# A change to a kernel

A Trainium2 kernel in raw Bass. Each change is traced through the code before it is run; then its result is given, and at the end why.

## The inputs

From the reference program:

~~~python
kernel_name = 'mk_vit_tower_d1_tok_img1024_r4_007efb'
~~~

The reference program's inputs, by name, type and shape:

~~~text
x: float32 [64, 3, 96, 96]
L0_tok_W: float32 [256, 768]
L0_tok_b: float32 [256]
L0_attn_g1: float32 [256]
L0_attn_b1: float32 [256]
L0_attn_Wa: float32 [256, 256]
L0_attn_ba: float32 [256]
L0_attn_Wb: float32 [256, 256]
L0_attn_bb: float32 [256]
L0_attn_Wc: float32 [256, 256]
L0_attn_bc: float32 [256]
L0_attn_g2: float32 [256]
L0_attn_b2: float32 [256]
L0_attn_W1: float32 [256, 1024]
L0_attn_bm1: float32 [1024]
L0_attn_W2: float32 [1024, 256]
L0_attn_bm2: float32 [256]
L0_ffn_w_q: float32 [256, 2048]
L0_ffn_bn_gamma: float32 [2048]
L0_ffn_bn_beta: float32 [2048]
L0_ffn_keys: float32 [8, 64, 2, 128]
L0_ffn_down_embed: float32 [4096, 256]
L0_ffn_up_embed: float32 [4096, 256]
~~~

## The kernel

This version passes the check below. Parts that the changes do not touch are left out, as marked.

~~~python
from contextlib import ExitStack
import numpy as np
import concourse.bass as bass
from concourse import mybir
ALU = mybir.AluOpType
ACT = mybir.ActivationFunctionType
AX_X = mybir.AxisListType.X
F32 = mybir.dt.float32
F16 = mybir.dt.float16
U32 = mybir.dt.uint32
P = 128
IMAGES, SEQ, DIM, PATCH = 64, 36, 256, 768
TOKENS = IMAGES * SEQ
TILES = TOKENS // P
HALVES = 2
BT = 3
BLK = BT * P
BPH = TILES // HALVES // BT
HT = BT * BPH
DC = DIM // P
KC = PATCH // P
HID = 1024
HC = HID // P
HEADS, NKEYS, TOPK = 8, 64, 8
PH = 2 * HEADS
QC = PH * P
PICKS = HEADS * TOPK
EA, EB = 128, 32
GB = 2
GT = GB * P
NBLK = TOKENS // GT
TURN_FIRST, TURN_AT = 11, 5
UP_FIRST = EB - 4
BQ = EB // 2
PAIRS = P // 2
PCH = PAIRS // 2
W_SCALE = 2.0 ** 15
EPS = 1e-5
STEPS = [("Y", 0), ("Y", 1), ("tG", 0), ("Y", 2), ("tG", 1), ("G", 0), ("tG", 2), ("G", 1), ("C", 0),
         ("G", 2), ("tM", 0), ("C", 1), ("Ma", 0), ("tM", 1), ("C", 2), ("Mb", 0), ("Ma", 1), ("tM", 2),
         ("Mb", 1), ("tF", 0), ("Ma", 2), ("S", 0), ("R", 0), ("Mb", 2), ("tF", 1), ("R", 1), ("tF", 2),
         ("R", 2)]
ROW_STEPS = [("Y", 0), ("Y", 1), ("Y", 2), ("G", 0), ("C", 0), ("G", 1), ("C", 1), ("G", 2), ("C", 2),
             ("M", 0), ("M", 1), ("M", 2)]
def numbered(*kinds):
    order = [s for s in STEPS if s[0] in kinds]
    return {s: n for n, s in enumerate(order)}, len(order)
ROW_USE, ROW_USES = numbered("Y", "Mb", "S")
COL_USE, COL_USES = numbered("tG", "tM", "tF", "C")
COLS_USE, COLS_USES = numbered("tG", "tM")
FREE_USE, FREES = numbered("tF", "C")
OUT_USE = {}
_n = 0
for _s in STEPS:
    if _s[0] in ("G", "Ma"):
        OUT_USE[_s] = _n
        _n += 3 * DC if _s[0] == "G" else HC
OUT_USES = _n
OB = 3
LOOP_CHAIN = 42
TOPK_LINKS, HOT_LINKS = 12, 4
assert OUT_USES % OB == 0
def vit_tower_kernel(nc, t):
    ctx = ExitStack()
    with ctx:
        def sem(name):
            return ctx.enter_context(nc.semaphore(name))
        def sb(name, shape, dt=F32):
            return ctx.enter_context(nc.sbuf_tensor(name, shape, dt))
        ps = ctx.enter_context(nc.psum_tensor("ps", [P, 8, 512], F32))
        down_w = sb("down_w", [P, DC, EB, EA])
        ident = sb("ident", [P, P])
        row_exp = sb("row_exp", [P, PICKS])
        neg_half = sb("neg_half", [P, PH])
        ARENA = 38144
        arena = sb("arena", [P, ARENA])
        at = [0]
        def carve(*shape, dt=F32):
            n = int(np.prod(shape)) // (2 if dt == F16 else 1)
            v = arena[:, at[0]:at[0] + n]
            at[0] += n
            assert at[0] <= ARENA, at[0]
            if dt != F32:
                v = v.bitcast(dt)
            if len(shape) == 2:
                v = v.rearrange("p (a b) -> p a b", a=shape[0])
            elif len(shape) == 3:
                v = v.rearrange("p (a b c) -> p a b c", a=shape[0], b=shape[1])
            elif len(shape) == 4:
                v = v.rearrange("p (a b c d) -> p a b c d", a=shape[0], b=shape[1], c=shape[2])
            return v
# ... lines 92 to 101 left out
        resid = carve(BPH, BT, DIM)
# ... lines 103 to 107 left out
        feat = carve(BPH, DC, BLK)
# ... lines 109 to 122 left out
        at[0] = 0
        up_w = carve(EB, DIM)
        iota_a = carve(EA, PCH, dt=F16)
        assert at[0] <= acts_at
        at[0] = acts_at
        acts = carve(2, EB, GT)
        hot_a = carve(2, EA, PCH, dt=F16)
        hot_b_hi = carve(2, 2 * EB, PCH, dt=F16)
        hot_b_lo = carve(2, 2 * EB, PCH, dt=F16)
        sims = carve(PH * NKEYS)
        pair_sums = carve(HEADS, TOPK * TOPK)
        out_row = carve(2, DIM)
        res_row = carve(2, DIM)
        picked = sims[:, :].rearrange("p (n j) -> p n j", j=TOPK)
        feat2 = sb("feat2", [P, 2, DC, GT])
        w_sim = sb("w_sim", [P, DC, PH * NKEYS])
# ... lines 139 to 150 left out
        mean_c = sb("mean_c", [P, DC])
# ... lines 152 to 155 left out
        q_scale = sb("q_scale", [P, PH])
        q_shift = sb("q_shift", [P, PH])
        q_tmp = sb("q_tmp", [P, PH])
        iota8 = sb("iota8", [P, TOPK])
        spare = sb("spare", [P, 1])
        zero_w = sb("zero_w", [P, P])
        iota_row = sb("iota_row", [P, EA], F16)
# ... lines 163 to 178 left out
        def row_slot(j):
            return ps[:, j // 2, (j % 2) * DIM:(j % 2) * DIM + DIM]
        def back_slot(j):
            return ps[:, 2 + j // 2, (j % 2) * DIM:(j % 2) * DIM + DIM]
        def col_slot(c):
            return ps[:, 2 + c, 0:BLK]
        def out_slot(n):
            return ps[:, 4 + n % OB, 0:BLK]
        moments = ps[:, 7, :]
        folded = ps[:, 2:6, :].rearrange("p a b -> p (a b)")
# ... lines 189 to 192 left out
        s_bar = sem("barrier_tables_in")
        s_tab = sem("down_table_in")
        s_up = sem("up_table_in")
        s_first_patch = [sem(f"first_patches_in{j}") for j in range(BT)]
        s_gatew = sem("gate_weights_in")
        s_mlpw = sem("mlp_weights_in")
        s_qw = sem("query_weights_in")
# ... lines 200 to 218 left out
        s_first = sem("first_column_ready")
# ... lines 220 to 226 left out
        s_bact = sem("barrier_act")
        s_qvf = sem("query_moment_free")
        s_f2 = [sem("features2_in0"), sem("features2_in1")]
        s_res = [sem("resid_in0"), sem("resid_in1")]
        s_sim = sem("sims_ready")
        s_simf = sem("sims_free")
        s_d = sem("down_ready")
        s_a = sem("acts_ready")
# ... lines 235 to 245 left out
        s_st = [sem("stored0"), sem("stored1")]
        block = ctx.enter_context(nc.Block())
        @block.sync
        def _(sp):
# ... lines 250 to 255 left out
            sp.dma_start(w_mlp1, t["w_mlp1"]).then_inc(s_mlpw, 16)
            sp.dma_start(w_mlp2, t["w_mlp2"]).then_inc(s_mlpw, 16)
            sp.dma_start(w_q, t["w_q"]).then_inc(s_qw, 16)
            sp.dma_start(down_w[:, :, :, :], t["down"]).then_inc(s_tab, 16)
            for k in range(BPH):
                sp.wait_ge(s_row, BT * (ROW_USE["Y", k] + 1))
                if k == 0:
# ... lines 263 to 282 left out
            for k in range(BPH):
                sp.wait_ge(s_sp2[k], 16 * (HALVES + 1))
                sp.wait_ge(s_sp1[k], 16 * (HALVES + 1))
            for r in range(2):
                sp.dma_start(res_row[:, r], t["resid"][:, r, :]).then_inc(s_res[r], 16)
            def block2(i, par, last):
                for r in range(2):
                    T = 2 * i + r
                    sp.wait_ge(s_of, T + 3)
                    sp.dma_start(t["out"][:, bass.ds(T, 1) if not isinstance(T, int) else slice(T, T + 1), :],
                                 out_row[:, r:r + 1, :]).then_inc(s_st[r], 16)
                    if not last:
                        sp.dma_start(res_row[:, r:r + 1, :],
                                     t["resid"][:, bass.ds(T + 2, 1) if not isinstance(T, int) else slice(T + 2, T + 3), :]) \
                            .then_inc(s_res[r], 16)
            def load2(i, par):
                sp.wait_ge(s_d, 16 * (i - 1))
                off = i * GT
                sp.dma_start(feat2[:, par], t["feat"][:, :, bass.ds(off, GT) if not isinstance(i, int) else slice(off, off + GT)]) \
                    .then_inc(s_f2[par], 16)
            for i in range(2):
                sp.wait_ge(s_sim, GB * (i + 1))
# ... lines 305 to 311 left out
            for i in range(NBLK - 3, NBLK):
                block2(i, i % 2, i == NBLK - 1)
            for r in range(2):
                sp.wait_ge(s_st[r], 16 + 16 * NBLK)
        @block.gpsimd
        def _(pool):
            chain = [0]
            def link(ins):
                chain[0] += 1
                ins.then_inc(s_pool, 1)
                pool.wait_ge(s_pool, chain[0])
            link(pool.memset(ident[:, :], 0.0))
            pool.affine_select(out=ident[:, :], in_=ident[:, :], compare_op=ALU.not_equal, fill=1.0,
                               base=0, pattern=[[-1, P]], channel_multiplier=1).then_inc(s_const, 1)
            pool.memset(row_exp[:, :], float(np.exp(1.0))).then_inc(s_const, 1)
            pool.memset(neg_half[:, :], -0.5).then_inc(s_const, 1)
            pool.iota(iota8[:, :], pattern=[[1, TOPK]], base=0, channel_multiplier=0,
                      allow_small_or_imprecise_dtypes=True).then_inc(s_const, 1)
            pool.iota(iota_row[:, :], pattern=[[1, EA]], base=0, channel_multiplier=0,
                      allow_small_or_imprecise_dtypes=True).then_inc(s_const, 1)
            pool.wait_ge(s_const, 5)
            def rstd_step(n):
                pool.wait_ge(s_var, n)
                pool.tensor_tensor(rstd[:, :], var_eps[:, :], neg_half[:, 0:BT], ALU.pow).then_inc(s_rstd, 1)
            with pool.Fori(0, HALVES) as hf:
                nv = [0]
                per_v = 4 * BPH
                def rstd_next():
                    nv[0] += 1
                    rstd_step(hf * per_v + nv[0])
                def centre(k):
                    pool.wait_ge(s_xn, hf * BPH + k + 1)
                    if k == 0:
                        pool.wait_ge(s_rowf, (hf * ROW_USES + ROW_USE["S", 0] + 2) * BT)
                    pool.tensor_tensor(centred[:, k], normed[:, k],
                                       shift.unsqueeze(1).to_broadcast([P, BT, DIM]), ALU.subtract) \
                        .then_inc(s_cen, 1)
                for kind, k in ROW_STEPS:
                    if kind == "Y":
                        rstd_next()
                        rstd_next()
                    elif kind == "C":
                        rstd_next()
                        pool.wait_ge(s_h2, hf * BPH + k + 1)
                        a = resid[:, k]
                        pool.tensor_tensor(a, a, embed[:, k], ALU.add).then_inc(s_pool, 1)
                        pool.wait_ge(s_pool, hf * BPH + k + 1 + chain[0])
                        pool.tensor_tensor(a, a, mlp_bias.unsqueeze(1).to_broadcast([P, BT, DIM]), ALU.add) \
                            .then_inc(s_base, 1)
                    elif kind == "M":
                        if k == 2:
                            centre(0)
                            centre(1)
                        rstd_next()
                centre(2)
                assert nv[0] == per_v
            pool.wait_ge(s_b, 4)
            pool.tensor_tensor(q_scale[:, :], q_vare[:, :], neg_half[:, :], ALU.pow).then_inc(s_bpool, 1)
            def exps_step(T):
                pool.wait_ge(s_ex, T + 1)
                pool.tensor_tensor(exps[:, :], row_exp[:, :], exps_in[:, :], ALU.pow).then_inc(s_e, 1)
            with pool.Fori(0, TILES) as T:
                exps_step(T)
        @block.scalar
        def _(act):
            loads = [("tok_b", tok_bias), ("pos", pos_row), ("mlp_b2", mlp_bias)]
            for name, dst in loads:
                act.dma_start(dst, t[name].to_broadcast([P, DIM])).then_inc(s_bp, 16)
            for name, dst in [("col_par", col_par[:, :, :]), ("gate_b", gate_bias[:, :, :]),
                              ("mlp_b1", hid_bias[:, :]), ("bn_par", bn_par[:, :, :])]:
# ... lines 382 to 386 left out
            with act.Fori(0, HALVES) as hf:
                for kind, k in STEPS:
# ... lines 389 to 404 left out
                    elif kind == "Ma":
                        for n in range(HC):
                            act.wait_ge(s_out, hf * OUT_USES + OUT_USE[kind, k] + n + 1)
                            nc.scalar.activation(hidden[:, n, :], out_slot(OUT_USE[kind, k] + n), ACT.Gelu,
                                                 bias=hid_bias[:, n:n + 1]).then_inc(s_outf, 1)
                    elif kind == "tF":
                        act.wait_ge(s_col, hf * COL_USES + COL_USE[kind, k] + 1)
                        act.wait_ge(s_sp2[k], hf * 16 + 16)
                        for c in range(DC):
                            ins = nc.scalar.activation(feat[:, k, c, :], col_slot(c), ACT.Copy,
                                                       accum_out=sums[:, c, bass.ds(hf * BPH + k, 1)])
                        ins.then_inc(s_colf, 1)
                        if k == 0:
                            act.wait_ge(s_colf, hf * FREES + FREE_USE[kind, k] + 2)
                            nc.scalar.activation(first_col[:, bass.ds(hf, 1), :],
                                                 feat[:, 0, :, 0:1].rearrange("p c o -> p o c"),
                                                 ACT.Copy).then_inc(s_first, 1)
                    elif kind == "S":
                        act.wait_ge(s_row, (hf * ROW_USES + ROW_USE[kind, 0] + 1) * BT)
                        nc.scalar.activation(shift, row_slot(0), ACT.Copy).then_inc(s_rowf, BT)
            def copy_turned(T):
                act.wait_ge(s_v, T + 1)
                for m in range(2):
                    p0 = m * PAIRS
                    ins = nc.scalar.activation(
                        turned[p0:p0 + PAIRS, :, :],
                        ps[p0:p0 + PAIRS, 6, 0:3 * P].rearrange("p (c n) -> p c n", c=3)[:, :, p0:p0 + PAIRS],
                        ACT.Copy)
                ins.then_inc(s_tv, 1)
            def gelus(i, par, first, end):
                for q in range(first, end):
                    act.wait_ge(s_d, 16 * i + q + 1)
                    nc.scalar.activation(acts[:, par, 2 * q:2 * q + 2, :],
                                         ps[:, q % 2, :].rearrange("p (b n) -> p b n", b=2),
                                         ACT.Gelu_apprx_tanh).then_inc(s_a, 1)
            act.wait_ge(s_cen, HALVES * BPH)
            gelus(0, 0, 0, BQ)
            act.wait_ge(s_bpe, 2)
            nc.scalar.activation(w_sim[:, :, :].rearrange("p c n -> p (c n)"), folded, ACT.Copy).then_inc(s_bact, 1)
            for k in range(BPH):
                act.wait_ge(s_sp1[k], 16 * (HALVES + 1))
                act.wait_ge(s_sp2[k], 16 * (HALVES + 1))
            gelus(1, 1, 0, TURN_FIRST)
            copy_turned(0)
            gelus(1, 1, TURN_FIRST, BQ)
            copy_turned(1)
            gelus(2, 0, 0, TURN_AT)
            copy_turned(2)
            gelus(2, 0, TURN_AT, BQ // 2)
            def full_block(i, par, more):
                copy_turned(2 * i + 1)
                gelus(i + 1, 1 - par, BQ // 2, BQ // 2 + TURN_AT)
                copy_turned(2 * i + 2)
                gelus(i + 1, 1 - par, BQ // 2 + TURN_AT, BQ)
                if more:
                    gelus(i + 2, par, 0, BQ // 2)
            with act.Fori(1, NBLK - 2, 2) as i:
                for n in range(2):
                    full_block(i + n, 1 - n, True)
            full_block(NBLK - 2, 1, False)
            copy_turned(TILES - 1)
        @block.tensor
        def _(pe):
# ... lines 468 to 476 left out
                def cols_free(step):
                    order = [x for x in STEPS if x in COL_USE]
                    before = order[order.index(step) - 1]
                    if before in COLS_USE:
                        pe.wait_ge(s_colsb, hf * COLS_USES + COLS_USE[before] + 1)
                    elif step == order[0]:
                        pe.wait_ge(s_colf, hf * FREES + 1)
                    else:
                        pe.wait_ge(s_colf, hf * FREES + FREE_USE[before] + 2)
                def turn(src, kind, k, ready):
                    pe.wait_ge(ready, hf * BPH + k + 1)
                    cols_free((kind, k))
                    for c in range(DC):
                        for j in range(BT):
                            ins = nc.tensor.transpose(col_slot(c)[:, j * P:(j + 1) * P],
                                                      src[:, k, j, c * P:(c + 1) * P], ident[:, :])
                    ins.then_inc(s_col, 1)
                def rows_free(kind, k, j):
                    pe.wait_ge(s_rowf, (hf * ROW_USES + ROW_USE[kind, k]) * BT + max(j + 1, 2))
# ... lines 496 to 561 left out
            def down(i, par, first, end):
                for q in range(first, end):
                    pe.wait_ge(s_a, 16 * i + q + 1)
                    for b in range(2):
                        for c in range(DC):
                            ins = nc.tensor.matmul(ps[:, q % 2, b * GT:(b + 1) * GT], down_w[:, c, 2 * q + b, :],
                                                   feat2[:, par, c, :], start=(c == 0), stop=(c == DC - 1))
                    ins.then_inc(s_d, 1)
            pe.sem_inc(s_a, 2)
            pe.wait_ge(s_tab, 16)
            pe.wait_ge(s_rowf, (HALVES * ROW_USES + 1) * BT)
            pe.wait_ge(s_b, 2)
            for c in range(DC):
                ins = nc.tensor.matmul(back_slot(0)[:, c * P:(c + 1) * P], delta[:, c:c + 1].to_broadcast([P, P]),
                                       ident[:, :], start=True, stop=True)
            ins.then_inc(s_bpe, 1)
            pe.wait_ge(s_f2[0], 16)
            down(0, 0, 0, 4)
            pe.wait_ge(s_qw, 16)
            pe.wait_ge(s_b, 3)
            for h in range(PH):
# ... lines 583 to 585 left out
                    ins = nc.tensor.matmul(ps[:, 4 + h % OB, 0:DIM + 1], w_q[:, c, h * P:(h + 1) * P],
                                           cov[:, c, :], start=(c == 0), stop=(c == DC - 1))
                ins.then_inc(s_mom, 1)
            down(0, 0, 4, BQ)
            pe.wait_ge(s_b, 6)
            pe.wait_ge(s_bar, 32)
            for c in range(DC):
# ... lines 593 to 608 left out
            def sim(i, par, tiles):
                for r in tiles:
                    pe.wait_ge(s_simf, 2 * i + r + 1)
                    for n in range(2):
                        for c in range(DC):
                            ins = nc.tensor.matmul(ps[:, 4 + n, :], feat2[:, par, c, r * P:(r + 1) * P],
                                                   w_sim[:, c, n * 512:(n + 1) * 512],
                                                   start=(c == 0), stop=(c == DC - 1))
                    ins.then_inc(s_sim, 1)
            def turn_picks(i, r):
                pe.wait_ge(s_pk, 2 * i + r + 1)
                pe.wait_ge(s_vf, 2 * i + r + 1)
                for m in range(3):
                    ins = nc.tensor.transpose(ps[:, 6, m * P:(m + 1) * P],
                                              picks[:, r, m, :, :].rearrange("p a b -> p (a b)"), ident[:, :])
                ins.then_inc(s_v, 1)
            def spread(i, r, between=None):
                for ch in range(PAIRS // 8):
                    if ch % 4 == 0:
                        pe.wait_ge(s_oh, (2 * i + r) * 2 + ch // 4 + 1)
                    pe.wait_ge(s_gf, (2 * i + r) * 8 + ch + 1)
                    for p in range(8):
                        tt = (ch % 4) * 8 + p
                        o = ps[:, 2 + ch % 2, p * 2 * EB:(p + 1) * 2 * EB]
                        nc.tensor.matmul(o, hot_a[:, ch // 4, :, tt], hot_b_hi[:, ch // 4, :, tt],
                                         start=True, stop=False)
                        ins = nc.tensor.matmul(o, hot_a[:, ch // 4, :, tt], hot_b_lo[:, ch // 4, :, tt],
                                               start=False, stop=True)
                    ins.then_inc(s_g, 1)
                    if between and ch % 2:
                        up(*between, UP_FIRST + ch // 2, UP_FIRST + ch // 2 + 1)
            def up(i, par, r, first, end):
                if first == 0:
                    pe.wait_ge(s_gf, (2 * i + r) * 8 + 8 + 2)
                    pe.wait_ge(s_of, 2 * i + r + 2)
                for b in range(first, end):
                    ins = nc.tensor.matmul(ps[:, 7, r * DIM:(r + 1) * DIM], acts[:, par, b, r * P:(r + 1) * P],
                                           up_w[:, b, :], start=(b == 0), stop=(b == EB - 1))
                if end == EB:
                    ins.then_inc(s_o, 1)
            sim(0, 0, [0])
            pe.wait_ge(s_f2[1], 16)
            down(1, 1, 0, 1)
            sim(0, 0, [1])
            down(1, 1, 1, TURN_FIRST)
# ... lines 654 to 660 left out
            sim(1, 1, [0])
            up(0, 0, 1, 0, UP_FIRST)
            sim(1, 1, [1])
            pe.wait_ge(s_f2[0], 32)
            down(2, 0, 0, TURN_AT)
            turn_picks(1, 0)
            down(2, 0, TURN_AT, BQ // 2)
            def full_block(i, par, loads):
                other = 1 - par
                spread(i, 0, (i - 1, other, 1))
                turn_picks(i, 1)
                up(i, par, 0, 0, UP_FIRST)
                spread(i, 1, (i, par, 0))
                sim(i + 1, other, [0])
                up(i, par, 1, 0, UP_FIRST)
                sim(i + 1, other, [1])
                down(i + 1, other, BQ // 2, BQ // 2 + TURN_AT)
                turn_picks(i + 1, 0)
                down(i + 1, other, BQ // 2 + TURN_AT, BQ)
                if loads is not None:
                    pe.wait_ge(s_f2[par], loads)
                    down(i + 2, par, 0, BQ // 2)
            with pe.Fori(1, NBLK - 2, 2) as i:
                for n in range(2):
                    full_block(i + n, 1 - n, i * 8 + (24 if n == 0 else 40))
            full_block(NBLK - 2, 1, None)
            last = NBLK - 1
            spread(last, 0, (last - 1, 1, 1))
            turn_picks(last, 1)
# ... lines 690 to 693 left out
        def _(dve):
            V = nc.vector
            V.memset(zero_w[:, :], 0.0).then_inc(s_dve, 1)
            def take_wait():
                return V.memset(spare[:, :], 0.0)
            for k in range(BPH):
                dve.sem_inc(s_sp1[k], 16)
            for r in range(2):
                dve.sem_inc(s_st[r], 16)
            dve.wait_ge(s_bp, 48)
            V.tensor_tensor(tok_bias, tok_bias, pos_row, ALU.add).then_inc(s_b, 1)
            dve.wait_ge(s_b, 1)
            with dve.Fori(0, HALVES) as hf:
                n_chain = [0]
                n_var = [0]
                def link(ins):
                    n_chain[0] += 1
                    ins.then_inc(s_dve, 1)
                    dve.wait_ge(s_dve, hf * LOOP_CHAIN + 1 + n_chain[0])
                def norm(src, dst, done):
                    for j in range(BT):
                        ins = V.bn_stats(stats[:, j, :], src[:, j, :])
                    link(ins)
                    take_wait()
                    for j in range(BT):
                        ins = V.bn_aggr(mv[:, j, :], stats[:, j, :])
                    link(ins)
                    V.tensor_scalar(var_eps[:, :], mv[:, :, 1], EPS, None, ALU.add).then_inc(s_var, 1)
                    n_var[0] += 1
                    dve.wait_ge(s_rstd, hf * (4 * BPH) + n_var[0])
                    for j in range(BT):
                        ins = V.tensor_scalar(dst[:, j, :], src[:, j, :], mv[:, j, 0:1], rstd[:, j:j + 1],
                                              ALU.subtract, ALU.mult)
                    if done is None:
                        link(ins)
                    else:
                        ins.then_inc(done, 1)
                for kind, k in ROW_STEPS:
# ... lines 732 to 764 left out
                        dve.wait_ge(s_colf, hf * FREES + FREE_USE[kind, k] + 2)
                        norm(resid[:, k], normed[:, k], s_h2)
                    elif kind == "M":
                        dve.wait_ge(s_base, hf * BPH + k + 1)
                        for j in range(BT):
                            dve.wait_ge(s_row, (hf * ROW_USES + ROW_USE["Mb", k]) * BT + max(j + 1, 2))
                            V.tensor_tensor(embed[:, k, j, :], row_slot(j), resid[:, k, j, :], ALU.add) \
                                .then_inc(s_rowf, 1)
# ... lines 773 to 776 left out
            done = [1 + HALVES * LOOP_CHAIN]
            def link(ins):
                done[0] += 1
                ins.then_inc(s_dve, 1)
                dve.wait_ge(s_dve, done[0])
            dve.wait_ge(s_colf, HALVES * FREES + 1)
            link(V.tensor_reduce(mean_c[:, :], sums[:, :, :], AX_X, ALU.add))
            link(V.tensor_scalar(mean_c[:, :], mean_c[:, :], 1.0 / TOKENS, None, ALU.mult))
            V.tensor_tensor(delta[:, :], mean_c[:, :], first_col[:, 0, :], ALU.subtract).then_inc(s_b, 1)
            dve.wait_ge(s_b, 2)
            dve.wait_ge(s_bpe, 1)
            dve.wait_ge(s_mom, HALVES * BPH)
            for c in range(DC):
                ins = V.tensor_scalar(outer[:, c, :], back_slot(0), delta[:, c:c + 1], None, ALU.mult)
            link(ins)
            link(V.tensor_copy(cov[:, :, DIM], mean_c[:, :]))
            V.scalar_tensor_tensor(out=cov[:, :, 0:DIM], in0=moments.rearrange("p (c n) -> p c n", c=DC),
                                   scalar=1.0 / TOKENS, in1=outer, op0=ALU.mult, op1=ALU.subtract) \
                .then_inc(s_b, 1)
            dve.wait_ge(s_bar, 32)
            dve.wait_ge(s_par, 16 * 4)
            for h in range(PH):
                dve.wait_ge(s_mom, HALVES * BPH + h + 1)
                if h:
                    dve.wait_ge(s_qvf, h)
# ... lines 802 to 859 left out
            def experts(r, lk):
                key_x, key_y = keys_xy[:, 0, :], keys_xy[:, 1, :]
                lk(V.tensor_scalar(upper[:, :], key_y, float(EB), None, ALU.is_ge))
                V.scalar_tensor_tensor(out=picks[:, r, 0, :, :],
                                       in0=key_x.unsqueeze(1).to_broadcast([P, 2, PICKS]), scalar=2.0,
                                       in1=upper[:, :].unsqueeze(1).to_broadcast([P, 2, PICKS]),
                                       op0=ALU.mult, op1=ALU.add)
                lk(V.scalar_tensor_tensor(out=picks[:, r, 1, 0, :], in0=upper[:, :], scalar=-float(EB),
                                          in1=key_y, op0=ALU.mult, op1=ALU.add))
                V.tensor_scalar(picks[:, r, 1, 1, :], picks[:, r, 1, 0, :], float(EB), None, ALU.add)
            def weights(T, r, lk):
                dve.wait_ge(s_e, T + 1)
                e3 = exps[:, :].rearrange("p (h k) -> p h k", h=HEADS)
                lk(V.tensor_reduce(norm_z[:, :], e3, AX_X, ALU.add))
                lk(V.reciprocal(inv_z[:, :], norm_z[:, :]))
                for m in range(2):
                    ins = V.scalar_tensor_tensor(out=picks[:, r, 2, m, :].rearrange("p (h k) -> p h k", h=HEADS),
                                                 in0=e3, scalar=W_SCALE,
                                                 in1=inv_z[:, :].unsqueeze(2).to_broadcast([P, HEADS, TOPK]),
                                                 op0=ALU.mult, op1=ALU.mult)
                ins.then_inc(s_pk, 1)
# ... lines 881 to 898 left out
            def products(i, par, r):
                dve.wait_ge(s_a, 16 * i + 16 + 2)
                for ch in range(PAIRS // 8):
                    dve.wait_ge(s_g, (2 * i + r) * 8 + ch + 1)
                    a = acts[:, par, :, r * P:(r + 1) * P].rearrange("p b (m t) -> p m b t", m=2)[
                        :, :, :, ch * 8:(ch + 1) * 8]
                    g = ps[:, 2 + ch % 2, :].rearrange("p (t m b) -> p m b t", m=2, b=EB)
                    V.tensor_tensor(a, a, g, ALU.mult).then_inc(s_gf, 1)
            def final(i, r):
                T = 2 * i + r
                dve.wait_ge(s_o, T + 1)
                dve.wait_ge(s_res[r], 16 * i + 16)
                dve.wait_ge(s_st[r], 16 * i + 16)
                V.scalar_tensor_tensor(out=out_row[:, r, :], in0=ps[:, 7, r * DIM:(r + 1) * DIM],
                                       scalar=1.0 / W_SCALE, in1=res_row[:, r, :], op0=ALU.mult,
                                       op1=ALU.add).then_inc(s_of, 1)
            def linker(first):
                n = [0]
                def lk(ins):
                    n[0] += 1
                    ins.then_inc(s_dve, 1)
                    dve.wait_ge(s_dve, first + n[0])
                return lk, n
            lk, n = linker(start_chain)
            def choices(i, par, lk):
                top_keys(2 * i + 2, lk)
                top_pairs(lk)
                experts(0, lk)
                top_keys(2 * i + 3, lk)
                weights(2 * i + 2, 0, lk)
                top_pairs(lk)
                experts(1, lk)
                hots(2 * i + 2, lk)
                weights(2 * i + 3, 1, lk)
# ... lines 933 to 947 left out
            def full_block(i, par, lk):
                products(i, par, 0)
                final(i - 1, 1)
                hots(2 * i + 1, lk)
                products(i, par, 1)
                final(i, 0)
                choices(i, par, lk)
# ... lines 955 to 970 left out
def kernel(x, L0_tok_W, L0_tok_b, L0_attn_g1, L0_attn_b1, L0_attn_Wa, L0_attn_ba, L0_attn_Wb, L0_attn_bb,
# ... lines 972 to 975 left out
    def rows(w):
        w = np.asarray(w)
        return w.reshape(-1, P, w.shape[1]).transpose(1, 0, 2)
    def columns(v):
        return np.asarray(v).reshape(-1, P).T
# ... lines 981 to 987 left out
    arrays = {
# ... lines 989 to 1000 left out
        "w_q_t": rows(w_q.T),
        "bn_par": np.stack([columns(L0_ffn_bn_gamma), columns(L0_ffn_bn_beta)], axis=1),
        "keys_t": np.asarray(L0_ffn_keys).transpose(3, 2, 0, 1).reshape(P, PH, NKEYS),
        "down": np.asarray(L0_ffn_down_embed).T.reshape(DC, P, EA, EB).transpose(1, 0, 3, 2),
        "up": np.asarray(L0_ffn_up_embed).reshape(EA, EB, DIM),
    }
    arrays = {"in_" + k: np.ascontiguousarray(v) for k, v in arrays.items()}
    nc = bacc.Bacc("TRN2", target_bir_lowering=False, num_devices=1)
    t = {k[3:]: nc.dram_tensor(k, v.shape, mybir.dt.from_np(v.dtype), kind="ExternalInput").ap()
         for k, v in arrays.items()}
    t["resid"] = nc.dram_tensor("resid_dram", (P, TILES, DIM), F32, kind="Internal").ap()
    t["feat"] = nc.dram_tensor("feat_dram", (P, DC, TOKENS), F32, kind="Internal").ap()
    out = nc.dram_tensor("out", (TOKENS, DIM), F32, kind="ExternalOutput").ap()
# ... lines 1014 to 1018 left out
~~~

## The check

Each version is built for the chip and then run in the instruction-level simulator with its race detector on. The run must end, and the outputs must be finite and agree with the reference within bounds. A version can fail by a data race, a semaphore race, a deadlock, NaN or inf, wrong values, a read of memory that it has not written, or a refusal by the build. The simulator fills memory that was never written with NaN and refuses most reads of bytes that still belong to an earlier tile. The race detector takes semaphore waits and drains, with what follows from them, as order. Queue order serves between TensorE's matmuls and transposes, except in the row-tile case below; on another engine it does not order a compute instruction's write after an earlier compute instruction's read, whatever the distance. It also counts as data races, when nothing orders them, two engines on one PSUM bank and 32-partition quadrant, reads included; two matmuls from different row tiles of one tiling mode into one bank and quadrant; and two Pool instructions in which different Q7 cores both read or both write the same 16 partitions, the cores being counted from each operand's start partition. A wait on an engine's compute instruction covers its earlier compute instructions. Most reads of SBUF or PSUM bytes last written under another tensor's name are refused, padding included.

## Change 1, to the kernel above

~~~diff
--- before.py
+++ after.py
@@ -34,8 +34,10 @@
 BQ = EB // 2
 PAIRS = P // 2
 PCH = PAIRS // 2
+X_SCALE = 2.0 ** 11
 W_SCALE = 2.0 ** 15
 EPS = 1e-5
+EXPONENT = 0x7F800000
 STEPS = [("Y", 0), ("Y", 1), ("tG", 0), ("Y", 2), ("tG", 1), ("G", 0), ("tG", 2), ("G", 1), ("C", 0),
          ("G", 2), ("tM", 0), ("C", 1), ("Ma", 0), ("tM", 1), ("C", 2), ("Mb", 0), ("Ma", 1), ("tM", 2),
          ("Mb", 1), ("tF", 0), ("Ma", 2), ("S", 0), ("R", 0), ("Mb", 2), ("tF", 1), ("R", 1), ("tF", 2),
@@ -49,6 +51,7 @@
 COL_USE, COL_USES = numbered("tG", "tM", "tF", "C")
 COLS_USE, COLS_USES = numbered("tG", "tM")
 FREE_USE, FREES = numbered("tF", "C")
+PART_PRODUCTS = [(w, x, c) for c in range(DC) for w, x in ((0, 0), (0, 1), (1, 0))]
 OUT_USE = {}
 _n = 0
 for _s in STEPS:
@@ -68,11 +71,13 @@
         def sb(name, shape, dt=F32):
             return ctx.enter_context(nc.sbuf_tensor(name, shape, dt))
         ps = ctx.enter_context(nc.psum_tensor("ps", [P, 8, 512], F32))
-        down_w = sb("down_w", [P, DC, EB, EA])
+        down_w = sb("down_w", [P, EB + 1, DC * EA])
+        down_parts = down_w[:, :, :].rearrange("p b n -> p (b n)").bitcast(F16) \
+            .rearrange("p (b h n) -> p b h n", b=EB + 1, h=2)
         ident = sb("ident", [P, P])
         row_exp = sb("row_exp", [P, PICKS])
         neg_half = sb("neg_half", [P, PH])
-        ARENA = 38144
+        ARENA = 37888
         arena = sb("arena", [P, ARENA])
         at = [0]
         def carve(*shape, dt=F32):
@@ -123,6 +128,8 @@
         at[0] = 0
         up_w = carve(EB, DIM)
         iota_a = carve(EA, PCH, dt=F16)
+        feat_parts = [carve(2, DC * GT, dt=F16)]
+        res_row = [carve(DIM)]
         assert at[0] <= acts_at
         at[0] = acts_at
         acts = carve(2, EB, GT)
@@ -131,8 +138,8 @@
         hot_b_lo = carve(2, 2 * EB, PCH, dt=F16)
         sims = carve(PH * NKEYS)
         pair_sums = carve(HEADS, TOPK * TOPK)
-        out_row = carve(2, DIM)
-        res_row = carve(2, DIM)
+        feat_parts.append(carve(2, DC * GT, dt=F16))
+        res_row.append(carve(DIM))
         picked = sims[:, :].rearrange("p (n j) -> p n j", j=TOPK)
         feat2 = sb("feat2", [P, 2, DC, GT])
         w_sim = sb("w_sim", [P, DC, PH * NKEYS])
@@ -156,6 +163,13 @@
         q_scale = sb("q_scale", [P, PH])
         q_shift = sb("q_shift", [P, PH])
         q_tmp = sb("q_tmp", [P, PH])
+        table_max = sb("table_max", [P, HALVES])
+        row_max = sb("row_max", [P, 1])
+        all_max = sb("all_max", [P, 1])
+        power = sb("power", [P, 1], U32)
+        inverse = sb("inverse", [P, 1], U32)
+        table_scale = sb("table_scale", [P, 1])
+        act_scale = sb("act_scale", [P, 1])
         iota8 = sb("iota8", [P, TOPK])
         spare = sb("spare", [P, 1])
         zero_w = sb("zero_w", [P, P])
@@ -193,6 +207,12 @@
         s_bar = sem("barrier_tables_in")
         s_tab = sem("down_table_in")
         s_up = sem("up_table_in")
+        s_scale = sem("table_scale_ready")
+        s_scaled = sem("table_scaled")
+        s_thi = sem("table_first_parts_ready")
+        s_split = sem("table_parts_ready")
+        s_fhi = sem("feature_first_parts_ready")
+        s_fsplit = sem("feature_parts_ready")
         s_first_patch = [sem(f"first_patches_in{j}") for j in range(BT)]
         s_gatew = sem("gate_weights_in")
         s_mlpw = sem("mlp_weights_in")
@@ -256,7 +276,7 @@
             sp.dma_start(w_mlp1, t["w_mlp1"]).then_inc(s_mlpw, 16)
             sp.dma_start(w_mlp2, t["w_mlp2"]).then_inc(s_mlpw, 16)
             sp.dma_start(w_q, t["w_q"]).then_inc(s_qw, 16)
-            sp.dma_start(down_w[:, :, :, :], t["down"]).then_inc(s_tab, 16)
+            sp.dma_start(down_w[:, 1:EB + 1, :], t["down"]).then_inc(s_tab, 16)
             for k in range(BPH):
                 sp.wait_ge(s_row, BT * (ROW_USE["Y", k] + 1))
                 if k == 0:
@@ -284,15 +304,16 @@
                 sp.wait_ge(s_sp2[k], 16 * (HALVES + 1))
                 sp.wait_ge(s_sp1[k], 16 * (HALVES + 1))
             for r in range(2):
-                sp.dma_start(res_row[:, r], t["resid"][:, r, :]).then_inc(s_res[r], 16)
+                sp.dma_start(res_row[r], t["resid"][:, r, :]).then_inc(s_res[r], 16)
             def block2(i, par, last):
                 for r in range(2):
                     T = 2 * i + r
                     sp.wait_ge(s_of, T + 3)
                     sp.dma_start(t["out"][:, bass.ds(T, 1) if not isinstance(T, int) else slice(T, T + 1), :],
-                                 out_row[:, r:r + 1, :]).then_inc(s_st[r], 16)
+                                 res_row[r].unsqueeze(1)).then_inc(s_st[r], 16)
                     if not last:
-                        sp.dma_start(res_row[:, r:r + 1, :],
+                        sp.wait_ge(s_st[r], 16 * i + 16)
+                        sp.dma_start(res_row[r].unsqueeze(1),
                                      t["resid"][:, bass.ds(T + 2, 1) if not isinstance(T, int) else slice(T + 2, T + 3), :]) \
                             .then_inc(s_res[r], 16)
             def load2(i, par):
@@ -312,7 +333,7 @@
             for i in range(NBLK - 3, NBLK):
                 block2(i, i % 2, i == NBLK - 1)
             for r in range(2):
-                sp.wait_ge(s_st[r], 16 + 16 * NBLK)
+                sp.wait_ge(s_st[r], 16 * NBLK)
         @block.gpsimd
         def _(pool):
             chain = [0]
@@ -365,13 +386,45 @@
                         rstd_next()
                 centre(2)
                 assert nv[0] == per_v
+            def split_table(q):
+                pool.wait_ge(s_d, q + 1)
+                scaled = down_w[:, bass.ds(2 * q + 1, 2), :]
+                pool.tensor_scalar(scaled, scaled, table_scale[:, 0:1], None, ALU.mult).then_inc(s_scaled, 1)
+                pool.wait_ge(s_scaled, q + 1)
+                for n in range(2):
+                    b = q * 2 + n
+                    hi = down_parts[:, bass.ds(b, 1), 0, :]
+                    pool.tensor_copy(hi, down_w[:, bass.ds(b + 1, 1), :]).then_inc(s_thi, 1)
+                    pool.wait_ge(s_thi, b + 1)
+                    pool.tensor_tensor(down_parts[:, bass.ds(b, 1), 1, :], down_w[:, bass.ds(b + 1, 1), :], hi,
+                                       ALU.subtract).then_inc(s_split, 1)
+            pool.wait_ge(s_scale, 1)
+            with pool.Fori(0, 4) as q:
+                split_table(q)
             pool.wait_ge(s_b, 4)
             pool.tensor_tensor(q_scale[:, :], q_vare[:, :], neg_half[:, :], ALU.pow).then_inc(s_bpool, 1)
+            with pool.Fori(4, BQ) as q:
+                split_table(q)
             def exps_step(T):
                 pool.wait_ge(s_ex, T + 1)
                 pool.tensor_tensor(exps[:, :], row_exp[:, :], exps_in[:, :], ALU.pow).then_inc(s_e, 1)
-            with pool.Fori(0, TILES) as T:
-                exps_step(T)
+            def split_features(i, par):
+                pool.wait_ge(s_fhi, i)
+                pool.tensor_tensor(feat_parts[par][:, 1, :], feat2[:, par].rearrange("p c n -> p (c n)"),
+                                   feat_parts[par][:, 0, :], ALU.subtract).then_inc(s_fsplit, 1)
+            split_features(1, 1)
+            exps_step(0)
+            exps_step(1)
+            split_features(2, 0)
+            exps_step(2)
+            exps_step(3)
+            with pool.Fori(1, NBLK - 2, 2) as i:
+                for n in range(2):
+                    split_features(i + n + 2, 1 - n)
+                    exps_step(2 * (i + n) + 2)
+                    exps_step(2 * (i + n) + 3)
+            exps_step(TILES - 2)
+            exps_step(TILES - 1)
         @block.scalar
         def _(act):
             loads = [("tok_b", tok_bias), ("pos", pos_row), ("mlp_b2", mlp_bias)]
@@ -411,14 +464,14 @@
                         act.wait_ge(s_col, hf * COL_USES + COL_USE[kind, k] + 1)
                         act.wait_ge(s_sp2[k], hf * 16 + 16)
                         for c in range(DC):
-                            ins = nc.scalar.activation(feat[:, k, c, :], col_slot(c), ACT.Copy,
+                            ins = nc.scalar.activation(feat[:, k, c, :], col_slot(c), ACT.Copy, scale=X_SCALE,
                                                        accum_out=sums[:, c, bass.ds(hf * BPH + k, 1)])
                         ins.then_inc(s_colf, 1)
                         if k == 0:
                             act.wait_ge(s_colf, hf * FREES + FREE_USE[kind, k] + 2)
                             nc.scalar.activation(first_col[:, bass.ds(hf, 1), :],
                                                  feat[:, 0, :, 0:1].rearrange("p c o -> p o c"),
-                                                 ACT.Copy).then_inc(s_first, 1)
+                                                 ACT.Copy, scale=1.0 / X_SCALE).then_inc(s_first, 1)
                     elif kind == "S":
                         act.wait_ge(s_row, (hf * ROW_USES + ROW_USE[kind, 0] + 1) * BT)
                         nc.scalar.activation(shift, row_slot(0), ACT.Copy).then_inc(s_rowf, BT)
@@ -431,37 +484,48 @@
                         ps[p0:p0 + PAIRS, 6, 0:3 * P].rearrange("p (c n) -> p c n", c=3)[:, :, p0:p0 + PAIRS],
                         ACT.Copy)
                 ins.then_inc(s_tv, 1)
-            def gelus(i, par, first, end):
+            def split_features(i, par, loads):
+                act.wait_ge(s_f2[par], loads)
+                nc.scalar.activation(feat_parts[par][:, 0, :], feat2[:, par].rearrange("p c n -> p (c n)"),
+                                     ACT.Copy).then_inc(s_fhi, 1)
+            def gelus(i, par, first, end, scale):
                 for q in range(first, end):
                     act.wait_ge(s_d, 16 * i + q + 1)
                     nc.scalar.activation(acts[:, par, 2 * q:2 * q + 2, :],
                                          ps[:, q % 2, :].rearrange("p (b n) -> p b n", b=2),
-                                         ACT.Gelu_apprx_tanh).then_inc(s_a, 1)
+                                         ACT.Gelu_apprx_tanh, scale=scale).then_inc(s_a, 1)
             act.wait_ge(s_cen, HALVES * BPH)
-            gelus(0, 0, 0, BQ)
+            gelus(0, 0, 0, BQ, 1.0 / X_SCALE)
+            act.wait_ge(s_scale, 1)
             act.wait_ge(s_bpe, 2)
-            nc.scalar.activation(w_sim[:, :, :].rearrange("p c n -> p (c n)"), folded, ACT.Copy).then_inc(s_bact, 1)
+            nc.scalar.activation(w_sim[:, :, :].rearrange("p c n -> p (c n)"), folded, ACT.Copy,
+                                 scale=1.0 / X_SCALE).then_inc(s_bact, 1)
             for k in range(BPH):
                 act.wait_ge(s_sp1[k], 16 * (HALVES + 1))
                 act.wait_ge(s_sp2[k], 16 * (HALVES + 1))
-            gelus(1, 1, 0, TURN_FIRST)
+            split_features(1, 1, 16)
+            back = act_scale[:, 0:1]
+            gelus(1, 1, 0, TURN_FIRST, back)
             copy_turned(0)
-            gelus(1, 1, TURN_FIRST, BQ)
+            gelus(1, 1, TURN_FIRST, BQ, back)
+            split_features(2, 0, 32)
             copy_turned(1)
-            gelus(2, 0, 0, TURN_AT)
+            gelus(2, 0, 0, TURN_AT, back)
             copy_turned(2)
-            gelus(2, 0, TURN_AT, BQ // 2)
-            def full_block(i, par, more):
+            gelus(2, 0, TURN_AT, BQ // 2, back)
+            def full_block(i, par, loads):
                 copy_turned(2 * i + 1)
-                gelus(i + 1, 1 - par, BQ // 2, BQ // 2 + TURN_AT)
+                if loads is not None:
+                    split_features(i + 2, par, loads)
+                gelus(i + 1, 1 - par, BQ // 2, BQ // 2 + TURN_AT, back)
                 copy_turned(2 * i + 2)
-                gelus(i + 1, 1 - par, BQ // 2 + TURN_AT, BQ)
-                if more:
-                    gelus(i + 2, par, 0, BQ // 2)
+                gelus(i + 1, 1 - par, BQ // 2 + TURN_AT, BQ, back)
+                if loads is not None:
+                    gelus(i + 2, par, 0, BQ // 2, back)
             with act.Fori(1, NBLK - 2, 2) as i:
                 for n in range(2):
-                    full_block(i + n, 1 - n, True)
-            full_block(NBLK - 2, 1, False)
+                    full_block(i + n, 1 - n, i * 8 + (24 if n == 0 else 40))
+            full_block(NBLK - 2, 1, None)
             copy_turned(TILES - 1)
         @block.tensor
         def _(pe):
@@ -563,9 +627,20 @@
                 for q in range(first, end):
                     pe.wait_ge(s_a, 16 * i + q + 1)
                     for b in range(2):
+                        for n, (w, x, c) in enumerate(PART_PRODUCTS):
+                            ins = nc.tensor.matmul(ps[:, q % 2, b * GT:(b + 1) * GT],
+                                                   down_parts[:, 2 * q + b, w, c * EA:(c + 1) * EA],
+                                                   feat_parts[par][:, x, c * GT:(c + 1) * GT],
+                                                   start=(n == 0), stop=(n == len(PART_PRODUCTS) - 1))
+                    ins.then_inc(s_d, 1)
+            def first_down(first, end):
+                for q in range(first, end):
+                    pe.wait_ge(s_a, q + 1)
+                    for b in range(2):
                         for c in range(DC):
-                            ins = nc.tensor.matmul(ps[:, q % 2, b * GT:(b + 1) * GT], down_w[:, c, 2 * q + b, :],
-                                                   feat2[:, par, c, :], start=(c == 0), stop=(c == DC - 1))
+                            ins = nc.tensor.matmul(ps[:, q % 2, b * GT:(b + 1) * GT],
+                                                   down_w[:, 1 + 2 * q + b, c * EA:(c + 1) * EA],
+                                                   feat2[:, 0, c, :], start=(c == 0), stop=(c == DC - 1))
                     ins.then_inc(s_d, 1)
             pe.sem_inc(s_a, 2)
             pe.wait_ge(s_tab, 16)
@@ -574,9 +649,11 @@
             for c in range(DC):
                 ins = nc.tensor.matmul(back_slot(0)[:, c * P:(c + 1) * P], delta[:, c:c + 1].to_broadcast([P, P]),
                                        ident[:, :], start=True, stop=True)
+            ins = nc.tensor.matmul(back_slot(1)[:, 0:P], row_max[:, 0:1].to_broadcast([P, P]), ident[:, :],
+                                   start=True, stop=True)
             ins.then_inc(s_bpe, 1)
             pe.wait_ge(s_f2[0], 16)
-            down(0, 0, 0, 4)
+            first_down(0, 4)
             pe.wait_ge(s_qw, 16)
             pe.wait_ge(s_b, 3)
             for h in range(PH):
@@ -586,7 +663,7 @@
                     ins = nc.tensor.matmul(ps[:, 4 + h % OB, 0:DIM + 1], w_q[:, c, h * P:(h + 1) * P],
                                            cov[:, c, :], start=(c == 0), stop=(c == DC - 1))
                 ins.then_inc(s_mom, 1)
-            down(0, 0, 4, BQ)
+            first_down(4, BQ)
             pe.wait_ge(s_b, 6)
             pe.wait_ge(s_bar, 32)
             for c in range(DC):
@@ -647,7 +724,8 @@
                 if end == EB:
                     ins.then_inc(s_o, 1)
             sim(0, 0, [0])
-            pe.wait_ge(s_f2[1], 16)
+            pe.wait_ge(s_split, EB)
+            pe.wait_ge(s_fsplit, 1)
             down(1, 1, 0, 1)
             sim(0, 0, [1])
             down(1, 1, 1, TURN_FIRST)
@@ -661,11 +739,11 @@
             sim(1, 1, [0])
             up(0, 0, 1, 0, UP_FIRST)
             sim(1, 1, [1])
-            pe.wait_ge(s_f2[0], 32)
+            pe.wait_ge(s_fsplit, 2)
             down(2, 0, 0, TURN_AT)
             turn_picks(1, 0)
             down(2, 0, TURN_AT, BQ // 2)
-            def full_block(i, par, loads):
+            def full_block(i, par, more):
                 other = 1 - par
                 spread(i, 0, (i - 1, other, 1))
                 turn_picks(i, 1)
@@ -677,13 +755,13 @@
                 down(i + 1, other, BQ // 2, BQ // 2 + TURN_AT)
                 turn_picks(i + 1, 0)
                 down(i + 1, other, BQ // 2 + TURN_AT, BQ)
-                if loads is not None:
-                    pe.wait_ge(s_f2[par], loads)
+                if more:
+                    pe.wait_ge(s_fsplit, i + 2)
                     down(i + 2, par, 0, BQ // 2)
             with pe.Fori(1, NBLK - 2, 2) as i:
                 for n in range(2):
-                    full_block(i + n, 1 - n, i * 8 + (24 if n == 0 else 40))
-            full_block(NBLK - 2, 1, None)
+                    full_block(i + n, 1 - n, True)
+            full_block(NBLK - 2, 1, False)
             last = NBLK - 1
             spread(last, 0, (last - 1, 1, 1))
             turn_picks(last, 1)
@@ -698,8 +776,6 @@
                 return V.memset(spare[:, :], 0.0)
             for k in range(BPH):
                 dve.sem_inc(s_sp1[k], 16)
-            for r in range(2):
-                dve.sem_inc(s_st[r], 16)
             dve.wait_ge(s_bp, 48)
             V.tensor_tensor(tok_bias, tok_bias, pos_row, ALU.add).then_inc(s_b, 1)
             dve.wait_ge(s_b, 1)
@@ -765,6 +841,12 @@
                         dve.wait_ge(s_colf, hf * FREES + FREE_USE[kind, k] + 2)
                         norm(resid[:, k], normed[:, k], s_h2)
                     elif kind == "M":
+                        if k == 2:
+                            dve.wait_ge(s_tab, 16)
+                            V.tensor_reduce(table_max[:, bass.ds(hf, 1)],
+                                            down_w[:, bass.ds(hf * (EB // HALVES) + 1, EB // HALVES), :]
+                                            .rearrange("p b n -> p (b n)"), AX_X, ALU.max,
+                                            apply_absolute_value=True)
                         dve.wait_ge(s_base, hf * BPH + k + 1)
                         for j in range(BT):
                             dve.wait_ge(s_row, (hf * ROW_USES + ROW_USE["Mb", k]) * BT + max(j + 1, 2))
@@ -779,9 +861,10 @@
                 done[0] += 1
                 ins.then_inc(s_dve, 1)
                 dve.wait_ge(s_dve, done[0])
+            link(V.tensor_reduce(row_max[:, :], table_max[:, :], AX_X, ALU.max))
             dve.wait_ge(s_colf, HALVES * FREES + 1)
             link(V.tensor_reduce(mean_c[:, :], sums[:, :, :], AX_X, ALU.add))
-            link(V.tensor_scalar(mean_c[:, :], mean_c[:, :], 1.0 / TOKENS, None, ALU.mult))
+            link(V.tensor_scalar(mean_c[:, :], mean_c[:, :], 1.0 / (TOKENS * X_SCALE), None, ALU.mult))
             V.tensor_tensor(delta[:, :], mean_c[:, :], first_col[:, 0, :], ALU.subtract).then_inc(s_b, 1)
             dve.wait_ge(s_b, 2)
             dve.wait_ge(s_bpe, 1)
@@ -793,6 +876,13 @@
             V.scalar_tensor_tensor(out=cov[:, :, 0:DIM], in0=moments.rearrange("p (c n) -> p c n", c=DC),
                                    scalar=1.0 / TOKENS, in1=outer, op0=ALU.mult, op1=ALU.subtract) \
                 .then_inc(s_b, 1)
+            link(V.tensor_reduce(all_max[:, :], back_slot(1)[:, 0:P], AX_X, ALU.max))
+            link(V.tensor_scalar(all_max[:, :], all_max[:, :], 2.0 ** -100, None, ALU.max))
+            link(V.tensor_scalar(power[:, :], all_max[:, :].bitcast(U32), EXPONENT, None, ALU.bitwise_and))
+            link(V.tensor_scalar(inverse[:, :], power[:, :], EXPONENT, None, ALU.bitwise_xor))
+            link(V.tensor_scalar(table_scale[:, :], inverse[:, :].bitcast(F32), 2.0 ** 13, None, ALU.mult))
+            V.tensor_scalar(act_scale[:, :], power[:, :].bitcast(F32), 2.0 ** -14 / X_SCALE, None, ALU.mult) \
+                .then_inc(s_scale, 1)
             dve.wait_ge(s_bar, 32)
             dve.wait_ge(s_par, 16 * 4)
             for h in range(PH):
@@ -908,9 +998,8 @@
                 T = 2 * i + r
                 dve.wait_ge(s_o, T + 1)
                 dve.wait_ge(s_res[r], 16 * i + 16)
-                dve.wait_ge(s_st[r], 16 * i + 16)
-                V.scalar_tensor_tensor(out=out_row[:, r, :], in0=ps[:, 7, r * DIM:(r + 1) * DIM],
-                                       scalar=1.0 / W_SCALE, in1=res_row[:, r, :], op0=ALU.mult,
+                V.scalar_tensor_tensor(out=res_row[r], in0=ps[:, 7, r * DIM:(r + 1) * DIM],
+                                       scalar=1.0 / W_SCALE, in1=res_row[r], op0=ALU.mult,
                                        op1=ALU.add).then_inc(s_of, 1)
             def linker(first):
                 n = [0]
@@ -1001,7 +1090,8 @@
         "w_q_t": rows(w_q.T),
         "bn_par": np.stack([columns(L0_ffn_bn_gamma), columns(L0_ffn_bn_beta)], axis=1),
         "keys_t": np.asarray(L0_ffn_keys).transpose(3, 2, 0, 1).reshape(P, PH, NKEYS),
-        "down": np.asarray(L0_ffn_down_embed).T.reshape(DC, P, EA, EB).transpose(1, 0, 3, 2),
+        "down": np.asarray(L0_ffn_down_embed).T.reshape(DC, P, EA, EB).transpose(1, 3, 0, 2)
+                .reshape(P, EB, DC * EA),
         "up": np.asarray(L0_ffn_up_embed).reshape(EA, EB, DIM),
     }
     arrays = {"in_" + k: np.ascontiguousarray(v) for k, v in arrays.items()}
~~~

### Trace

1. Hunks in order.
- Constants `X_SCALE`, `EXPONENT`, `PART_PRODUCTS` (6 products).
- `down_w` becomes [128, 33, 256] fp32, with the F16 view `down_parts` [128, 33, 2, 256]. `ARENA` drops to 37888.
- Carves: `feat_parts[0]` and `res_row[0]` go after `iota_a`; `feat_parts[1]` and `res_row[1]` replace `out_row`/`res_row`.
- Seven small SBUF tensors and six semaphores are added.
- SP: the table loads into rows 1..32; stores come from `res_row[r]`; the `s_st` counts change.
- Pool: `split_table`, `split_features`, reordered `exps_step`.
- ACT: scales on tF, `first_col`, `w_sim` and the gelus; `split_features`.
- PE: `down` on parts, `first_down`, a matmul into `back_slot(1)`, waits on `s_split` and `s_fsplit`.
- DVE: the `s_st` seed goes; `table_max`, `row_max` and the scale chain are added; `final` works in place.
- Host: new `down` layout.

2. Space. `down_w` grows by 256 words and the arena shrinks by 256. The seven tensors add a few words. The second carve region held 512+512 words and now holds 512+256. The first region ends at 8192+2048+512+256 = 11008 words. `acts_at` and the phase-one carve total are left out, so both asserts stay open.

3. DVE chain counts. The `table_max` reduce has no `link`, so `LOOP_CHAIN = 42` holds. The post-loop `link` calls count through `done`. The line that sets `start_chain` is left out.

4. Is the write of `table_max` ordered before `V.tensor_reduce(row_max, table_max)`? The reduce at ("M", 2) carries no increment. Its successors in that step are the `tensor_tensor` adds and then lines 773 to 776, which are left out. Pool calls `rstd_next()` at each "M", which waits on `s_var`, and only `norm` raises `s_var`. So a `norm` follows the reduce in that step. Its `link(ins)` makes DVE wait on a later DVE instruction, and such a wait covers earlier ones. The read is ordered.

5. `row_max` to PE. It is linked, and then `delta` raises `s_b` to 2; PE has `pe.wait_ge(s_b, 2)` before the new matmul. `back_slot(1)` is bank 2, columns 256..383, apart from `back_slot(0)` at 0..255. Each matmul is a single start/stop group, so clearing the written-bits loses no data. `s_bpe` now rides on the new matmul, and DVE waits `s_bpe >= 1` before reading.

6. Bank 2 after the `all_max` reduce. The next PE write of bank 2 is `folded`, behind `pe.wait_ge(s_b, 6)`, which later DVE instructions raise. Between the two, PE writes banks 0, 1 and 4..6. No collision appears in the printed lines.

7. The scale. Let E be the biased exponent of the maximum. `power` = 2^(E-127). The xor gives exponent 255-E, so `inverse` = 2^(128-E) = 2/power. `table_scale` = 2^14/power, so scaled entries stay under 2^15, finite in fp16. `act_scale` = power·2^-14·2^-11 undoes both factors. How the builder encodes the integer immediate for bitwise ops is not shown. The Trainium skill (DVE: scalar operands, raw-bit mode, write accounting and state across instructions) states that in raw-bit mode an immediate is a raw 32-bit pattern, which fits.

8. `split_table` against PE. Trip q scales rows 2q+1 and 2q+2 and writes parts into rows 2q and 2q+1. `first_down` q reads rows 2q+1 and 2q+2, and `pool.wait_ge(s_d, q + 1)` covers it. For q=0 the rows written are 0, 1, 2; for q=15 they are 30, 31, 32. PE trip q+1 reads rows 2q+3 and 2q+4, which are untouched. The DVE reads of the table precede `s_scale`, which Pool awaits.

9. `split_table` against itself. For n=0, b=2q: the copy reads row b+1 and writes the first half of row b. After `wait_ge(s_thi, b + 1)`, the subtract reads row b+1 in full (1024 bytes) and writes the second half of row b, with `.then_inc(s_split, 1)`. For n=1 the next instruction is `pool.tensor_copy(hi, ...)` with `hi` = `down_parts[:, b+1, 0, :]`, the first 512 bytes of row b+1. Those are bytes the preceding subtract reads. Is there a wait between the two? The loop goes straight from the subtract to the copy. Pool never waits on `s_split`; its last wait, `s_thi >= b+1`, names the copy before the subtract. With q=0: the subtract for b=0 reads row 1, and the copy for b=1 overwrites bytes 0..511 of row 1. The check states that queue order off TensorE does not order a compute instruction's write after an earlier compute instruction's read, at any distance. This is an unordered write after read in SBUF, on the first trip.

10. Across trips. The subtract for b=2q+1 reads row 2q+2. The next trip scales rows 2q+3 and 2q+4 and waits on `s_scaled`, which covers that subtract before the copy into row 2q+2. Only the n=0 to n=1 step is open, and it recurs on all 16 trips.

11. Is step 9 reached? Pool needs `s_scale >= 1` and `s_d >= 1`. DVE reaches the scale chain after `s_bpe >= 1` and `s_mom >= 6`, as before. PE's `first_down(0, 4)` needs `s_f2[0]` and `s_a`: the seed of 2 plus the gelus of block 0, which use the immediate scale. No cycle blocks this.

12. Later Pool order. `q_scale` now waits behind four trips needing `s_d >= 4`, which PE gives before its `s_b >= 3` wait. The second loop needs `s_d` up to 16 from `first_down(4, BQ)`, which precedes `s_b >= 6`. PE's `wait_ge(s_split, 32)` is met after 16 trips of two.

13. Feature split. ACT issues blocks 1 and 2, then i+2 for i=1..6, giving `s_fhi` values 1..8. Pool waits for i and PE waits `s_fsplit >= i+2`, up to 8. The loads are 32 and 48 at i=1 and 64 and 80 at i=5, the same expression PE used. `load2` overwrites `feat2` after `s_d >= 16(i-1)`, and those matmuls follow `s_fsplit` of block i-2. Whether `feat·2^11` stays under 65504 is not settled by the printed lines.

14. Stores. With the seed removed, the store of block i brings `s_st[r]` to 16i+16, and SP waits for that before reloading `res_row[r]`. The last value is 16·9 = 144, equal to `16 * NBLK`. `final` waits `s_res[r] >= 16i+16`, which follows the earlier store. The first load into `res_row[0]`, at words 10752..11007, overlays phase-one carves that are left out.

15. Weighing. The write after read in step 9 is unordered on every schedule and occurs on Pool's first table trip, before any fp16 matmul. Possible earlier stops are build refusals (the asserts of step 2, the strided slice rearrange, the bitwise immediates), none of which the printed lines show. Overflow and tolerance come later. The forecast is a data race on `down_w` between Pool's subtract and the following copy.

Verdict before the run: it fails with a data race (chance of passing: 7 in 100).

### Result

The version failed with a data race.

~~~text
RaceCondition: Single-core race (core 0)
WRITE(down_w) without proper synchronization with prior op READ(down_w) which is Pool instruction #56, but this WRITE is only synchronized with Pool instructions through #55.
Prior Instruction I-435 :  PL TensorTensor out=[dt.float16@down_w_set:R[Pool_tmp_440][[16896, 128], [1, 256]]] in=[dt.float32@down_w_set:R[Pool_tmp_423][[8448, 128], [1, 256]], dt.float16@down_w_set:R[Pool_tmp_432][[16896, 128], [1, 256]]] op=AluOpType.subtract  update:S[table_parts_ready]++1
Current Instruction I-442 :  PL TensorCopy out=[dt.float16@down_w_set:R[Pool_tmp_455][[16896, 128], [1, 256]]] in=[dt.float32@down_w_set:R[Pool_tmp_449][[8448, 128], [1, 256]]]  update:S[table_first_parts_ready]++1
~~~

## Trying a fix

Step 9 found this fault. Pool instruction #56 (I-435) is its subtract, which raises `table_parts_ready`; I-442 is its next `tensor_copy`, ordered only through #55. The repair makes Pool wait on `s_split` after each subtract, which also orders the copy across trips.

~~~diff
--- before.py
+++ after.py
@@ -399,4 +399,5 @@
                     pool.tensor_tensor(down_parts[:, bass.ds(b, 1), 1, :], down_w[:, bass.ds(b + 1, 1), :], hi,
                                        ALU.subtract).then_inc(s_split, 1)
+                    pool.wait_ge(s_split, b + 1)
             pool.wait_ge(s_scale, 1)
             with pool.Fori(0, 4) as q:
~~~

The subtract for `b` brings `s_split` to `b + 1`, so the new wait holds the next copy until row `b + 1` has been read. Only Pool raises that semaphore, hence no new cycle, and PE still sees 32 = `EB`. The remaining risk lies in what the race hid: `feat_parts[0]` and `res_row[0]` over left-out phase-one carves, the bitwise immediates, and fp16 range or tolerance. The printed waits for these parts look complete. Chance of passing: 80 in 100.

The patched version passed the check.

The pass confirms that step 9's pair was the only fault the check meets; the patched version was not run on a chip. The wait cures it. It orders slightly more than needed: after n=1 it also holds the next trip's scaling, whose rows 2q+3 and 2q+4 that subtract does not touch, so that overlap is given up. Step 10 shows the copy across trips was already ordered by `s_scaled`. No printed line shows another place to mend.

## Why change 1 failed

The deciding rule is the check's: off TensorE, queue order does not order a compute instruction's write after an earlier compute instruction's read, whatever the distance. Before the change the table was loaded once and then only read by the printed lines, so no printed line rewrote its rows in place.

Harm on the chip is not settled (not run). The Trainium skill (GPSIMD Engine Reference) documents stale reads across Q7 cores; here each core keeps its own 16 partitions, and that page says that a core starts the next instruction as soon as it finishes its share of the one before, which speaks against harm.

The trace in hindsight. The verdict before the run was right; step 9 decided it. For the numbers of step 13, `i * 8 + 24` and `i * 8 + 40` give 32 and 48 at i=1, 64 and 80 at i=5; these hold on recount. The clause of step 13 that the matmuls before a `load2` follow `s_fsplit` does not fit `i = 2`: block 0 goes through `first_down`, which reads `feat2` itself with no split, and `s_d >= 16` covers those reads.

Steps 2, 3, 4, 6 and 14 rested partly on left-out lines; step 4 inferred a `norm` from Pool's `rstd_next()`. The run reaching the simulator settles the build doubts. The patched version keeps the carves, the scale chain with its bitwise immediates, and the feature split, so its pass settles overlay, overflow and tolerance for the check.

To carry over. When an engine other than TensorE overwrites bytes that it read before, list for each write every earlier read of those bytes on that engine, at any distance and through every view of the tensor. Then check that a drain, or a wait that covers the reader, stands before the write; a wait on a later compute instruction of that engine, or on what follows from it, covers the reader as well.
